# A change to a kernel

A Trainium2 kernel in raw Bass. Each change is traced through the code before it is run; then its result is given, and at the end why.

## The inputs

The reference program's inputs, by name, type and shape:

~~~text
x: float32 [64, 32, 512]
itok_B_0_15: int32 [64]
itok_B_0_31: int32 [64]
itok_Bx16_0_63: int32 [64, 16]
itok_B_207_1644: int32 [64]
L0_cond_weights: float32 [16, 32, 32]
L1_cond_weight: float32 [16, 512, 512]
L2_cond_weights: float32 [32, 32, 32]
L2_cond_biases: float32 [32, 1, 32]
L3_cond_Wq: float32 [4096, 512]
L3_cond_Wk: float32 [1024, 512]
L3_cond_Wv: float32 [1024, 512]
L3_cond_Wo: float32 [512, 4096]
L3_cond_q_norm_w: float32 [128]
L3_cond_k_norm_w: float32 [128]
L3_cond_k_cache: float32 [64, 32, 8, 128]
L3_cond_v_cache: float32 [64, 32, 8, 128]
~~~

## The kernel

This version passes the check below. Parts that the changes do not touch are left out, as marked.

~~~python
from contextlib import ExitStack
import numpy as np
import concourse.bass as bass
import concourse.mybir as mybir
ALU = mybir.AluOpType
ACT = mybir.ActivationFunctionType
F32 = mybir.dt.float32
F32R = mybir.dt.float32r
I32 = mybir.dt.int32
P = 128
B, S, HID = 64, 32, 512
ROWS = B * S
GB = P // S
G = B // GB
IC = HID // P
CONDS, SUBJ = 16, 32
D, HQ, HK = 128, 32, 8
REP = HQ // HK
PAGES, PSIZE, NPP = 64, 32, 16
# ... lines 20 to 25 left out
WV_EARLY = 1 + REP
# ... lines 27 to 34 left out
    exponent = np.arange(0, D, 2, dtype=np.float32) / np.float32(D)
    f = (1.0 / THETA ** exponent.astype(np.float64)).astype(np.float32)
    return np.concatenate([f, f]).reshape(P, 1)
class Alloc:
    def __init__(self, nc, ctx, stage):
        self.nc, self.ctx, self.stage = nc, ctx, stage
    def sb(self, name, shape, dt=F32):
        return self.ctx.enter_context(self.nc.sbuf_tensor(f"{self.stage}_{name}", shape, dt))
    def ps(self, name, cols=512):
        return self.ctx.enter_context(self.nc.psum_tensor(f"{self.stage}_{name}", [P, cols], F32))
    def sem(self, name, n=None):
        if n is None:
            return self.ctx.enter_context(self.nc.semaphore(f"{self.stage}_{name}"))
# ... lines 48 to 364 stand in the diff
    GC = G // RC
    with ExitStack() as ctx:
        a_ = Alloc(nc, ctx, "values")
        wv_nat = a_.sb("wv_nat", [P, HK - WV_EARLY, HID])
        wvt_hi = a_.sb("wvt_hi", [P, IC, KVD], F32R)
        wvt_lo = a_.sb("wvt_lo", [P, IC, KVD], F32R)
        v_out = [a_.sb(f"v_out{u}", [P, GB, HK // GB, D]) for u in range(U)]
        freq_sb = a_.sb("freq", [P, 1])
        wcol = a_.sb("wcol", [P, 4])
        seq_i = a_.sb("seq_i", [P, B], I32)
        seq_f = a_.sb("seq_f", [P, B])
        step_i = a_.sb("step_i", [P, S], I32)
        step_f = a_.sb("step_f", [P, S])
# ... lines 378 to 382 left out
        wv_loaded = a_.sem("wv_loaded")
# ... lines 384 to 397 left out
        block = ctx.enter_context(nc.Block())
# ... lines 399 to 409 left out
        def _(sp):
            for rc in range(RC):
                rows = slice(rc * 512, (rc + 1) * 512)
                sp.dma_start(f32(x3t_lo[:, :, rows]), x3t_dram[:, :, rows]).then_inc(x3t_loaded[rc], 16)
                if rc == 0:
                    load_wv(sp, wv, wv_nat, slice(WV_EARLY, HK), wv_loaded)
            sp.dma_start(seq_i[:], seqlens.rearrange("(o b) -> o b", o=1).to_broadcast([P, B])).then_inc(small_loaded, 16)
            sp.dma_start(pages_i[:], table.rearrange("(o b) n -> o b n", o=1).to_broadcast([P, B, NPP])).then_inc(small_loaded, 16)
# ... lines 418 to 420 left out
            for half in (slice(0, 64), slice(64, P)):
                partner = slice(64 - half.start, P - half.start)
                sp.dma_start(wcol[half, 2:3], qw.rearrange("(p o) -> p o", o=1)[partner]).then_inc(small_loaded, 16)
                sp.dma_start(wcol[half, 3:4], kw.rearrange("(p o) -> p o", o=1)[partner]).then_inc(small_loaded, 16)
            sp.wait_ge(w_ready, WV_EARLY)
            load_head_weights(sp, wq, wk, w_nat, 0, w_nat_loaded)
            with sp.Fori(0, G // U) as i:
                for u in range(U):
                    sp.wait_ge(v_ready[u], (i + 1) * 2)
                    for b in range(GB):
                        sp.dma_start(vn_dram[bass.ds((i * U + u) * GB + b, 1)].rearrange("b q s h d -> s (b q) (h d)"),
                                     v_out[u][b * S:(b + 1) * S].rearrange("s q h d -> s q (h d)")).then_inc(v_stored[u], 16)
            for u in range(U):
                sp.wait_ge(v_stored[u], 16 * GB * (G // U))
            sp.wait_ge(w_nat_loaded, 32)
        @block.gpsimd
        def _(pool):
            nc.gpsimd.iota(step_i[:], pattern=[[1, S]], base=0, channel_multiplier=0).then_inc(iotas, 1)
            pool.wait_ge(iotas, 1)
            for c in range(PPT):
                nc.gpsimd.iota(row_i[c * PSIZE:(c + 1) * PSIZE], pattern=[[1, 1]], base=0,
                               channel_multiplier=1).then_inc(iotas, 1)
            pool.wait_ge(iotas, 1 + PPT)
        @block.tensor
        def _(pe):
            pe.wait_ge(w_ready, HK)
            for g in range(G):
                u, before = g % U, g // U
                if g % GC == 0:
                    pe.wait_ge(x3t_lo_ready, g // GC + 1)
                if g >= U:
                    pe.wait_ge(v_ready[u], before * 2)
                rows = slice(g * P, (g + 1) * P)
                for n in range(2):
                    for c in range(IC):
                        for k, (x, w) in enumerate(((x3t_hi, wvt_hi), (x3t_hi, wvt_lo), (x3t_lo, wvt_hi))):
                            last = nc.tensor.matmul(v_ps[2 * u + n][:], x[:, c, rows], w[:, c, n * 512:(n + 1) * 512],
                                                    start=(c == 0 and k == 0), stop=(c == IC - 1 and k == 2))
                last.then_inc(v_done[u], 1)
        @block.scalar
        def _(act):
            def split_weights(h):
                if h == WV_EARLY:
                    act.wait_ge(wv_loaded, 16)
                nc.scalar.activation(wvt_hi[:, :, h * D:(h + 1) * D], wv_rows(h).rearrange("p (c e) -> p c e", c=IC),
                                     ACT.Copy).then_inc(wv_hi_ready, 1)
            def split_rows(rc):
                rows = slice(rc * 512, (rc + 1) * 512)
                act.wait_ge(x3t_loaded[rc], 16)
                nc.scalar.activation(x3t_hi[:, :, rows], f32(x3t_lo[:, :, rows]), ACT.Copy).then_inc(x3t_hi_ready, 1)
            split_all(split_weights, split_rows)
            def chunk(rc, first):
                for gg in range(GC):
                    u, before = gg % U, rc * (GC // U) + gg // U
                    act.wait_ge(v_done[u], before + 1)
                    if gg >= U or not first:
                        act.wait_ge(v_stored[u], before * (16 * GB))
                    for n in range(2):
                        nc.scalar.activation(v_out[u][:, :, n, :], v_ps[2 * u + n].rearrange("p (q d) -> p q d", q=GB),
                                             ACT.Copy).then_inc(v_ready[u], 1)
# ... lines 481 to 488 left out
        def _(dve):
# ... lines 490 to 494 left out
            def split_rows(rc):
                rows = slice(rc * 512, (rc + 1) * 512)
# ... lines 497 to 512 left out
            shape = [P, B, S]
# ... lines 514 to 527 left out
            for c in range(PPT):
                rows = slice(c * PSIZE, (c + 1) * PSIZE)
# ... lines 530 to 538 left out
def stage_projection(nc, wq, wk, ident, x3t_hi, x3t_lo, rope, w_nat, stat, qt_dram, kn_dram):
    with ExitStack() as ctx:
        a_ = Alloc(nc, ctx, "proj")
# ... lines 542 to 579 left out
        block = ctx.enter_context(nc.Block())
        def heads(engine, head):
# ... lines 582 to 589 left out
        def _(sp):
            def head(h, u, first, last):
                if not last:
                    sp.wait_ge(w_ready, M)
                    sp.wait_ge(w_ready, h * M + M)
                    load_head_weights(sp, wq, wk, w_nat, h + 1, w_loaded)
                for rc in range(RC):
                    sp.wait_ge(rotated, h * TPH + (rc + 1) * M)
                    sp.dma_start(qt_dram[bass.ds(h, 1), :, rc * CB:(rc + 1) * CB, :].rearrange("h d b n -> d (h b n)"),
                                 q_out[rc % 2].rearrange("d b r s -> d (b r s)")).then_inc(q_stored[rc % 2], 16)
                    sp.wait_ge(k_scaled, h * RC + (rc + 1))
                    sp.dma_start(kn_dram[rc * CB:(rc + 1) * CB, :, bass.ds(h, 1), :].rearrange("b d h s -> d b (h s)"),
                                 k_out[rc % 2][:]).then_inc(k_stored[rc % 2], 16)
            heads(sp, head)
            for n in range(2):
                sp.wait_ge(q_stored[n], 16 * HK * (RC // 2))
                sp.wait_ge(k_stored[n], 16 * HK * (RC // 2))
        @block.tensor
        def _(pe):
# ... lines 609 to 641 left out
        def _(act):
# ... lines 643 to 679 left out
        def _(dve):
# ... lines 681 to 733 left out
            qs = stat[:, :, 0:HK]
# ... lines 735 to 738 left out
        def _(pool):
# ... lines 740 to 756 left out
def stage_attention(nc, table, v_cache, ident, stat, v_index, kt, kn_dram, qt_dram, vn_dram, ot_dram):
    N = 2 * HK
    GH = 4
    RING = 8
    PAIRS = B // 2
# ... lines 762 to 772 left out
    with ExitStack() as ctx:
        a_ = Alloc(nc, ctx, "att")
# ... lines 775 to 797 left out
        turn_ps = a_.ps("turn")
# ... lines 799 to 817 left out
        turned = a_.sem("turned")
# ... lines 819 to 826 left out
        block = ctx.enter_context(nc.Block())
        @block.sync
        def _(sp):
            sp.dma_start(pages_sb[:], table.rearrange("(o b) n -> o (b n)", o=1)).then_inc(pages_loaded, 16)
            sp.wait_ge(pages_ready, 1)
            def load_keys(v, b, i, first):
                _, pages = nc.values_load_multi_w_load_instructions(
                    pages_sb[0:1, bass.ds(b * NPP, NPP)], engines=(mybir.EngineType.SP,), min_val=0, max_val=PAGES - 1,
                    skip_runtime_bounds_check_because="VectorE has put every page number between 0 and PAGES - 1")
# ... lines 836 to 848 left out
            def store(v, i):
                sp.wait_ge(pages_loaded, 16)
                sp.wait_ge(o_ready, i * (N // GH) + (v + 1) * (HK // GH))
                sp.dma_start(ot_dram[bass.ds(i * 2 + v, 1)].rearrange("b d h n -> d (b h n)"),
                             heads_out[v].rearrange("d h n -> d (h n)")).then_inc(o_stored[v], 16)
# ... lines 854 to 875 left out
        def _(pool):
            nc.gpsimd.iota(key_no_i[:], pattern=[[1, L]], base=0, channel_multiplier=0).then_inc(iota_done, 1)
            v_rows = v_cache.rearrange("n k h d -> (n k) (h d)")
            def load(v, b, t):
                if t == 0:
                    nc.gpsimd.tensor_copy(v_rows_of[v][:], v_index[:, bass.ds(b, 1), :].rearrange("p b t -> p (b t)")).then_inc(index_ready, 1)
                    pool.lower_val(b + 1)
                    pool.wait_ge(iota_done, 1)
                    pool.wait_ge(index_ready, b + 1)
                nc.gpsimd.indirect_dma_start(
                    values[v][:, t, :], None, v_rows,
                    bass.IndirectOffsetOnAxis(ap=v_rows_of[v][:, t:t + 1], axis=0)).then_inc(v_loaded[v], 16)
            def pair(i, first, last_pair):
                for n in range(N):
# ... lines 890 to 898 left out
                    if n % GH == GH - 1:
                        heads = slice(k - GH + 1, k + 1)
# ... lines 901 to 909 left out
        def _(pe):
# ... lines 911 to 927 left out
            def turn(i, n):
                m = n % N
                back = i if n >= 0 else i - 1
                pe.wait_ge(probs_ready, i * N + (n + 1))
                pe.wait_ge(kept, i * N + n)
                for t in range(PPT):
                    last = nc.tensor.transpose(turn_ps[:, t * P:(t + 1) * P], probs[:, m % RING, t * P:(t + 1) * P], ident[:])
                last.then_inc(turned, 1)
                if m % GH == GH - 1:
                    g = m // GH
                    pe.wait_ge(group_ready, back * (N // GH) + (g + 1))
                    nc.tensor.transpose(new_ps[:, 0:P], new_group[g % 2].rearrange("p h s -> p (h s)"), ident[:]).then_inc(new_turned, 1)
            def weigh(i, n):
# ... lines 941 to 953 left out
                if h % GH == GH - 1:
# ... lines 955 to 957 left out
                    for r in range(GH):
                        rows = slice(r * S, (r + 1) * S)
# ... lines 960 to 977 left out
        def _(act):
# ... lines 979 to 1030 left out
        def _(dve):
# ... lines 1032 to 1098 left out
def stage_output(nc, wo, ident, ot_dram, x3_dram, out):
    STEPS = RC * HK
    GC = 512 // P
    with ExitStack() as ctx:
        a_ = Alloc(nc, ctx, "out")
# ... lines 1104 to 1122 left out
        block = ctx.enter_context(nc.Block())
        @block.sync
        def _(sp):
            def load_wo(v, h):
                sp.dma_start(wo_raw[v][:], wo[bass.ds(h, 1)].rearrange("h p r o -> p (h r) o")).then_inc(wo_loaded[v], 16)
            def load_o(rc, h):
                sp.dma_start(o_raw[h % 2].rearrange("d b r s -> d b (r s)"),
                             ot_dram[bass.ds(rc * CB, CB), :, h, :].rearrange("b d n -> d b n")).then_inc(o_loaded[h % 2], 16)
            def load_x3(rc, g):
                sp.dma_start(y[g % 2][:], x3_dram[bass.ds((rc * GC + g) * P, P)]).then_inc(x3_loaded[g % 2], 16)
# ... lines 1133 to 1147 left out
            def end_chunk(rc, more):
# ... lines 1149 to 1153 left out
                for g in range(GC):
# ... lines 1155 to 1158 left out
                    sp.dma_start(out[bass.ds((rc * GC + g) * P, P)], y[g % 2][:]).then_inc(y_stored[g % 2], 16)
# ... lines 1160 to 1176 left out
        def _(pe):
            def products(rc, h, first):
                pe.wait_ge(o_lo_ready, rc * HK + (h + 1))
                for g in range(GC):
                    if h == 0 and not first:
                        pe.wait_ge(y_ready, (rc - 1) * GC + (g + 1))
                    rows = slice(g * GB, (g + 1) * GB)
# ... lines 1184 to 1198 left out
        def hi_is_free(engine, rc, h, first):
            if h >= 2:
                engine.wait_ge(step_done, rc * (HK - 1) + (h - 1))
            elif not first and h == 1:
                engine.wait_ge(product_done, rc * GC)
            elif not first:
                engine.wait_ge(step_done, rc * (HK - 1))
        @block.scalar
        def _(act):
            def split_weights(h):
                act.wait_ge(wo_loaded[h % 2], 16 * (h // 2) + 16)
                for r in range(REP):
                    nc.scalar.activation(wot_hi[:, h * REP + r, :], wo_raw[h % 2][:, r, :], ACT.Copy).then_inc(w_hi_ready, 1)
            def split(rc, h, first):
                act.wait_ge(o_loaded[h % 2], rc * (8 * HK) + (16 * (h // 2) + 16))
                hi_is_free(act, rc, h, first)
                nc.scalar.activation(o_hi[h % 2][:], o_raw[h % 2].rearrange("d b r s -> d r b s"), ACT.Copy).then_inc(o_hi_ready, 1)
# ... lines 1216 to 1224 left out
        def _(dve):
# ... lines 1226 to 1234 left out
            def finish(rc, g):
# ... lines 1236 to 1238 left out
                nc.vector.tensor_tensor(y[v][:], y_ps[g][:], y[v][:], ALU.add).then_inc(y_ready, 1)
# ... lines 1240 to 1245 left out
                split_weights(h)
                split(0, h)
            split(1, 0)
            chunk(0, True)
            with dve.Fori(1, RC - 1) as rc:
                for h in range(2, HK):
                    split(rc, h)
                split(rc + 1, 0)
                chunk(rc, True)
            for h in range(2, HK):
                split(RC - 1, h)
            chunk(RC - 1, False)
INPUTS = ["x", "itok_B_0_15", "itok_B_0_31", "itok_Bx16_0_63", "itok_B_207_1644", "L0_cond_weights",
# ... lines 1259 to 1264 stand in the diff
    "L3_cond_Wq": lambda a: a.reshape(HK, REP, D, IC, P).transpose(0, 4, 1, 3, 2),
    "L3_cond_Wo": lambda a: a.reshape(HID, HK, REP, D).transpose(1, 3, 2, 0),
}
def program(nc, ins, freq, out):
    (x, cond, subj, table, seqlens, w0, w1, w2, b2, wq, wk, wv, wo, qw, kw, kc, vc) = ins
    def scratch(name, shape):
        return nc.dram_tensor(name, shape, F32, kind="Internal").ap()
    x3_dram = scratch("x3_rows", [ROWS, HID])
    x3t_dram = scratch("x3_cols", [P, IC, ROWS])
    vn_dram = scratch("v_new", [B, GB, S, HK // GB, D])
    kn_dram = scratch("k_new_t", [B, D, HK, S])
    qt_dram = scratch("q_t", [HK, D, B, REP * S])
    ot_dram = scratch("o_t", [B, D, HK, REP * S])
# ... lines 1278 to 1289 stand in the diff
                stage_values(nc, wv, wq, wk, table, seqlens, freq, qw, kw, ident, x3t_hi, x3t_lo, rope, w_nat, stat, v_index,
                             x3t_dram, vn_dram)
                stage_projection(nc, wq, wk, ident, x3t_hi, x3t_lo, rope, w_nat, stat, qt_dram, kn_dram)
            stage_attention(nc, table, vc, ident, stat, v_index, kc, kn_dram, qt_dram, vn_dram, ot_dram)
        stage_output(nc, wo, ident, ot_dram, x3_dram, out.rearrange("b s t -> (b s) t"))
def kernel(**inputs):
    import concourse.bacc as bacc
    from concourse.bass_utils import run_bass_kernel_spmd
    nc = bacc.Bacc("TRN2", target_bir_lowering=False, num_devices=1)
    arrays, ins = {}, []
    for name in INPUTS:
        a = np.asarray(inputs[name])
        if name in LAYOUTS:
# ... lines 1303 to 1305 left out
        ins.append(nc.dram_tensor(name, a.shape, mybir.dt.from_np(a.dtype), kind="ExternalInput").ap())
# ... lines 1307 to 1312 left out
~~~

## The check

Each version is built for the chip and then run in the instruction-level simulator with its race detector on. The run must end, and the outputs must be finite and agree with the reference within bounds. A version can fail by a data race, a semaphore race, a deadlock, NaN or inf, wrong values, a read of memory that it has not written, or a refusal by the build. The simulator fills memory that was never written with NaN and refuses most reads of bytes that still belong to an earlier tile.

## Change 1, to the kernel above

~~~diff
--- before.py
+++ after.py
@@ -48,317 +48,346 @@
         return [self.ctx.enter_context(self.nc.semaphore(f"{self.stage}_{name}{i}")) for i in range(n)]
 def f32(ap):
     return ap.bitcast(F32)
-def stage_prep(nc, weight1, cond, subj, w0, w2, bias2, ident, adapters, tables):
-    cond_sb, subj_sb, w0_all, w2_all, bias_rows = tables
-    R = 4
+def load_wv(sp, wv, tile, heads, loaded):
+    sp.dma_start(tile[:], wv.rearrange("p h c e -> p h (c e)")[:, heads]).then_inc(loaded, 16)
+def stage_front(nc, x, weight1, cond, subj, w0, w2, bias2, wv, ident, w_nat, x3_dram, x3t_dram):
+    QUADS = G // 4
+    PAIRS = G // 2
+    UNITS = IC * QUADS
+    HB = 2 * GB
+    QB = 2 * HB
+    QR = 4 * P
+    CH = 4
+    CA = CONDS // CH
+    XR = 4
+    BY_POOL = ((0,), (HB - 1,))
+    BY_ACT = ((1, 2, 3), (4, 5, 6))
+    BY_DVE = ((4, 5, 6, 7), (0, 1, 2, 3))
     with ExitStack() as ctx:
-        a_ = Alloc(nc, ctx, "prep")
-        natural = [a_.sb(f"natural{r}", [P, IC, HID]) for r in range(R)]
-        turned = [a_.ps(f"turned{c}") for c in range(IC)]
+        a_ = Alloc(nc, ctx, "front")
+        cond_sb = a_.sb("cond_ids", [1, B], I32)
+        subj_sb = a_.sb("subj_ids", [1, B], I32)
+        w0_all = a_.sb("w0_all", [P, CONDS, S])
+        w2_all = a_.sb("w2_all", [P, SUBJ, S])
+        bias_all = a_.sb("bias_all", [P, SUBJ])
+        eye = a_.sb("eye", [P, S])
+        quadrant = a_.sb("quadrant", [P, GB])
+        diag0 = a_.sb("diag0", [P, G, P])
+        diag2 = a_.sb("diag2", [P, G, P])
+        bias = a_.sb("bias", [P, G])
+        xin = [a_.sb(f"xin{r}", [P, 2, HID]) for r in range(XR)]
+        x1t = a_.sb("x1t", [P, IC, ROWS])
+        adapters = [a_.sb(f"adapters{v}", [P, CONDS, IC, P]) for v in range(2)]
+        slots = [a_.sb(f"slots{h}", [P, HB, IC, P]) for h in range(2)]
+        x2 = [a_.sb(f"x2_{v}", [P, 4, P]) for v in range(2)]
+        x3 = [a_.sb(f"x3_{v}", [P, 4, P]) for v in range(2)]
+        x3t = [a_.sb(f"x3t{v}", [P, QR]) for v in range(2)]
+        x1_ps = [a_.ps(f"x1_{n}") for n in range(2)]
+        l1_ps = [a_.ps(f"l1_{v}") for v in range(2)]
+        l2_ps = [a_.ps(f"l2_{v}") for v in range(2)]
+        turn_ps = [a_.ps(f"turn{v}") for v in range(2)]
+        ids_loaded = a_.sem("ids_loaded")
+        ids_ready = a_.sem("ids_ready")
+        w0_loaded = a_.sem("w0_loaded")
+        w2_loaded = a_.sem("w2_loaded")
+        x_loaded = a_.sem("x_loaded", XR)
+        adapters_loaded = [a_.sem(f"adapters_loaded{v}", CH) for v in range(2)]
         ident_steps = a_.sem("ident_steps")
-        loaded = a_.sem("loaded", R)
-        tables_loaded = a_.sem("tables_loaded")
-        transposed = a_.sem("transposed")
-        evacuated = a_.sem("evacuated", IC)
+        diag_zero = a_.sem("diag_zero")
+        eye_ready = a_.sem("eye_ready")
+        w0_ready = a_.sem("w0_ready")
+        w2_ready = a_.sem("w2_ready")
+        diag0_ready = a_.sem("diag0_ready")
+        diag2_ready = a_.sem("diag2_ready")
+        bias_ready = a_.sem("bias_ready")
+        ones_added = a_.sem("ones_added")
+        x1_done = a_.sem("x1_done", 2)
+        x1_kept = a_.sem("x1_kept", 2)
+        slots_by_dve = a_.sem("slots_by_dve")
+        slots_by_act = a_.sem("slots_by_act")
+        slots_by_pool = a_.sem("slots_by_pool")
+        l1_halves = a_.sem("l1_halves")
+        x2_kept = a_.sem("x2_kept")
+        l2_done = a_.sem("l2_done")
+        x3_kept = a_.sem("x3_kept")
+        x3_turned = a_.sem("x3_turned")
+        x3t_kept = a_.sem("x3t_kept")
+        x3_stored = a_.sem("x3_stored", 2)
+        x3t_stored = a_.sem("x3t_stored", 2)
+        wv_loaded = a_.sem("wv_loaded")
         block = ctx.enter_context(nc.Block())
-        def load(sp, r, a):
-            sp.dma_start(natural[r][:], weight1[bass.ds(a, 1)].rearrange(
-                "a (oc p) i -> p (a oc) i", p=P)).then_inc(loaded[r], 16)
+        def numbers(table, etype, first, count, most):
+            _, ids = nc.values_load_multi_w_load_instructions(
+                table[0:1, first:first + count], engines=(etype,), min_val=0, max_val=most - 1,
+                skip_runtime_bounds_check_because="VectorE has put every number between 0 and the table's last row")
+            return ids
+        def fill(copy, done, ids, k, h, batches):
+            for a, b in zip(ids, batches):
+                copy(slots[h][:, b].rearrange("p c o -> p (c o)"),
+                     adapters[k // QUADS % 2][:, bass.ds(a, 1)].rearrange("p a c o -> p (a c o)")).then_inc(done, 1)
+        def may_fill(engine, k, h):
+            if k % QUADS == 0 and h == 0:
+                engine.wait_ge(ones_added, (k // QUADS + 1) * CH)
+            if k:
+                engine.wait_ge(l1_halves, (k - 1) * 2 + h + 1)
         @block.sync
         def _(sp):
-            for r in range(R):
-                load(sp, r, r)
-            with sp.Fori(0, CONDS // R - 1) as i:
-                for r in range(R):
-                    sp.wait_ge(transposed, (i * R + (r + 1)) * IC)
-                    load(sp, r, i * R + (r + R))
-            sp.dma_start(cond_sb[:], cond.rearrange("(o b) -> o b", o=1)).then_inc(tables_loaded, 16)
-            sp.dma_start(subj_sb[:], subj.rearrange("(o b) -> o b", o=1)).then_inc(tables_loaded, 16)
-            for q in range(GB):
-                sp.dma_start(w0_all[q * S:(q + 1) * S], w0.rearrange("n c d -> c n d")).then_inc(tables_loaded, 16)
-                sp.dma_start(w2_all[q * S:(q + 1) * S], w2.rearrange("n c d -> c n d")).then_inc(tables_loaded, 16)
-                sp.dma_start(bias_rows[:, q, :], bias2.rearrange("n o d -> n (o d)")).then_inc(tables_loaded, 16)
-            sp.wait_ge(tables_loaded, 16 * (2 + 3 * GB))
+            def load_x(p):
+                if p >= XR:
+                    for n in range(2):
+                        sp.wait_ge(x1_done[n], p - XR + 1)
+                sp.dma_start(xin[p % XR][:], x.rearrange("b s t -> (b s) t")[p * 2 * P:(p + 1) * 2 * P].rearrange("(g p) t -> p g t", p=P)
+                             ).then_inc(x_loaded[p % XR], 16)
+            def load_adapters(q):
+                if q >= 2:
+                    sp.wait_ge(slots_by_dve, (q - 1) * QUADS * 8)
+                    sp.wait_ge(slots_by_act, (q - 1) * QUADS * 6)
+                    sp.wait_ge(slots_by_pool, (q - 1) * QUADS * 2)
+                for j in range(CH):
+                    sp.dma_start(adapters[q % 2][:, j * CA:(j + 1) * CA].rearrange("p a c o -> p (a c o)"),
+                                 weight1[q, :, j * CA:(j + 1) * CA].rearrange("p a c o -> p (a c o)")).then_inc(adapters_loaded[q % 2][j], 16)
+            def store(k):
+                q, Q = divmod(k, QUADS)
+                rows = slice(Q * QR, (Q + 1) * QR)
+                sp.wait_ge(x3_kept, k + 1)
+                sp.dma_start(x3_dram[rows].rearrange("(g p) t -> p g t", p=P)[:, :, q * P:(q + 1) * P], x3[k % 2][:]).then_inc(x3_stored[k % 2], 16)
+                sp.wait_ge(x3t_kept, k + 1)
+                sp.dma_start(x3t_dram[:, q, rows], x3t[k % 2][:]).then_inc(x3t_stored[k % 2], 16)
+            sp.dma_start(cond_sb[:], cond.rearrange("(o b) -> o b", o=1)).then_inc(ids_loaded, 16)
+            sp.dma_start(subj_sb[:], subj.rearrange("(o b) -> o b", o=1)).then_inc(ids_loaded, 16)
+            sp.dma_start(w0_all.rearrange("p n d -> p (n d)"), w0).then_inc(w0_loaded, 16)
+            for p in range(2):
+                load_x(p)
+            load_adapters(0)
+            sp.dma_start(w2_all.rearrange("p n d -> p (n d)"), w2).then_inc(w2_loaded, 16)
+            sp.dma_start(bias_all[:], bias2).then_inc(w2_loaded, 16)
+            for p in range(2, XR):
+                load_x(p)
+            load_adapters(1)
+            for p in range(XR, PAIRS):
+                load_x(p)
+            for k in range(UNITS):
+                store(k)
+                if k == 2:
+                    load_adapters(2)
+                if k == 4:
+                    load_wv(sp, wv, w_nat, slice(0, WV_EARLY), wv_loaded)
+                if k == 6:
+                    load_adapters(3)
+            for v in range(2):
+                sp.wait_ge(x3_stored[v], 16 * (UNITS // 2))
+                sp.wait_ge(x3t_stored[v], 16 * (UNITS // 2))
+            sp.wait_ge(wv_loaded, 16)
         @block.gpsimd
         def _(pool):
+            copy = nc.gpsimd.tensor_copy
+            def maps2(Q):
+                subs = numbers(subj_sb, mybir.EngineType.Pool, Q * QB, QB, SUBJ)
+                for g in range(4):
+                    for b in range(GB):
+                        last = nc.gpsimd.tensor_tensor(diag2[:, Q * 4 + g, b * S:(b + 1) * S],
+                                                       w2_all[:, bass.ds(subs[g * GB + b], 1), :].rearrange("p n d -> p (n d)"),
+                                                       quadrant[:, b:b + 1].to_broadcast([P, S]), ALU.mult)
+                    last.then_inc(diag2_ready, 1)
+            def add_ones(q):
+                for j in range(CH):
+                    pool.wait_ge(adapters_loaded[q % 2][j], 16 * (q // 2) + 16)
+                    part = adapters[q % 2][:, j * CA:(j + 1) * CA, q, :]
+                    nc.gpsimd.tensor_tensor(part, part, ident[:].unsqueeze(1).to_broadcast([P, CA, P]), ALU.add).then_inc(ones_added, 1)
+            def fills(k):
+                for h in range(2):
+                    ids = numbers(cond_sb, mybir.EngineType.Pool, k % QUADS * QB + h * HB + BY_POOL[h][0], 1, CONDS)
+                    may_fill(pool, k, h)
+                    fill(copy, slots_by_pool, ids, k, h, BY_POOL[h])
             nc.gpsimd.memset(ident[:], 0.0).then_inc(ident_steps, 1)
             pool.wait_ge(ident_steps, 1)
             nc.gpsimd.affine_select(out=ident[:], in_=ident[:], compare_op=ALU.not_equal, fill=1.0,
                                     base=0, pattern=[[-1, P]], channel_multiplier=1).then_inc(ident_steps, 1)
-        @block.tensor
-        def _(pe):
-            pe.wait_ge(ident_steps, 2)
-            def adapters_of(i, first):
-                for r in range(R):
-                    pe.wait_ge(loaded[r], i * 16 + 16)
-                    for c in range(IC):
-                        if r or not first:
-                            pe.wait_ge(evacuated[c], i * R + r)
-                        for oc in range(IC):
-                            last = nc.tensor.transpose(turned[c][:, oc * P:(oc + 1) * P],
-                                                       natural[r][:, oc, c * P:(c + 1) * P], ident[:])
-                        last.then_inc(transposed, 1)
-            adapters_of(0, True)
-            with pe.Fori(1, CONDS // R) as i:
-                adapters_of(i, False)
+            nc.gpsimd.memset(diag0[:], 0.0).then_inc(diag_zero, 1)
+            pool.wait_ge(ident_steps, 2)
+            pool.wait_ge(ids_ready, 2)
+            add_ones(0)
+            fills(0)
+            pool.wait_ge(w2_ready, 2)
+            maps2(0)
+            for k in range(UNITS):
+                if k + 1 < UNITS:
+                    fills(k + 1)
+                if k + 1 < QUADS:
+                    maps2(k + 1)
+                if k % QUADS == 2 and k // QUADS + 1 < IC:
+                    add_ones(k // QUADS + 1)
         @block.vector
         def _(dve):
-            with dve.Fori(0, CONDS) as a:
-                for c in (0, 2):
-                    dve.wait_ge(transposed, a * IC + (c + 1))
-                    nc.vector.tensor_copy(adapters[:, bass.ds(a * IC + c, 1), :].rearrange("p a o -> p (a o)"),
-                                          turned[c][:]).then_inc(evacuated[c], 1)
-        @block.scalar
-        def _(act):
-            with act.Fori(0, CONDS) as a:
-                for c in (1, 3):
-                    act.wait_ge(transposed, a * IC + (c + 1))
-                    nc.scalar.activation(adapters[:, bass.ds(a * IC + c, 1), :].rearrange("p a o -> p (a o)"),
-                                         turned[c][:], ACT.Copy).then_inc(evacuated[c], 1)
-def load_wv(sp, wv, tile, heads, loaded):
-    sp.dma_start(tile[:], wv.rearrange("p h c e -> p h (c e)")[:, heads]).then_inc(loaded, 16)
-def stage_maps(nc, x, wv, ident, adapters, tables, w_nat, x3_dram, x3t_dram):
-    HALF = IC // 2
-    with ExitStack() as ctx:
-        a_ = Alloc(nc, ctx, "maps")
-        cond_sb, subj_sb, w0_all, w2_all, bias_rows = tables
-        bias_all = a_.sb("bias_all", [P, SUBJ])
-        diag0 = [a_.sb(f"diag0_{u}", [P, P]) for u in range(2)]
-        diag2 = [a_.sb(f"diag2_{u}", [P, P]) for u in range(2)]
-        bias = [a_.sb(f"bias{u}", [P, 1]) for u in range(2)]
-        slots = a_.sb("slots", [P, GB, IC, HID])
-        xin = [a_.sb(f"xin{u}", [P, HID]) for u in range(2)]
-        x12 = [a_.sb(f"x12_{u}", [P, HID]) for u in range(2)]
-        x1t = [a_.sb(f"x1t{u}", [P, IC, P]) for u in range(2)]
-        x3 = [a_.sb(f"x3_{u}", [P, HID]) for u in range(2)]
-        x3t = [a_.sb(f"x3t{u}", [P, IC, P]) for u in range(2)]
-        l0_ps, l1_ps, l2_ps = (a_.ps(f"l{n}") for n in range(3))
-        x1t_ps = a_.ps("x1t_bank")
-        x3t_ps = a_.ps("x3t_bank")
-        bias_ps = a_.ps("bias_turned")
-        bias_steps = a_.sem("bias_steps")
-        diag_zero = a_.sem("diag_zero")
-        diag0_ready = a_.sem("diag0_ready")
-        diag2_ready = a_.sem("diag2_ready")
-        xin_loaded = a_.sem("xin_loaded", 2)
-        l0_done = a_.sem("l0_done")
-        x1_ready = a_.sem("x1_ready")
-        x1_turned = a_.sem("x1_turned")
-        x1t_ready = a_.sem("x1t_ready")
-        slots_by_dve = a_.sem("slots_by_dve")
-        slots_by_act = a_.sem("slots_by_act")
-        l1_halves = a_.sem("l1_halves")
-        x2_ready = a_.sem("x2_ready")
-        l2_done = a_.sem("l2_done")
-        x3_ready = a_.sem("x3_ready")
-        x3_turned = a_.sem("x3_turned")
-        x3t_ready = a_.sem("x3t_ready")
-        x3_stored = a_.sem("x3_stored", 2)
-        wv_loaded = a_.sem("wv_loaded")
-        block = ctx.enter_context(nc.Block())
-        x_rows = x.rearrange("b s t -> (b s) t")
-        def groups(engine, step):
-            for i in range(2):
-                for u in range(2):
-                    step(i, u, i == 0 and u == 0, False)
-            with engine.Fori(2, G // 2 - 1) as i:
-                for u in range(2):
-                    step(i, u, False, False)
-            for u in range(2):
-                step(G // 2 - 1, u, False, u == 1)
-        @block.sync
-        def _(sp):
-            for u in range(2):
-                sp.dma_start(xin[u][:], x_rows[u * P:(u + 1) * P]).then_inc(xin_loaded[u], 16)
-            load_wv(sp, wv, w_nat, slice(0, WV_EARLY), wv_loaded)
-            sp.wait_ge(wv_loaded, 16)
-            def store_x3(i, u):
-                g = i * 2 + u
-                sp.wait_ge(wv_loaded, 16)
-                sp.wait_ge(x3_ready, g + 1)
-                sp.dma_start(x3_dram[bass.ds(g * P, P)], x3[u % 2][:]).then_inc(x3_stored[u % 2], 16)
-                sp.wait_ge(wv_loaded, 16)
-                sp.wait_ge(x3t_ready, g + 1)
-                sp.dma_start(x3t_dram[:, :, bass.ds(g * P, P)], x3t[u % 2][:]).then_inc(x3_stored[u % 2], 16)
-            def step(i, u, first, last, last_pair=False):
-                g = i * 2 + u
-                if not last_pair:
-                    sp.wait_ge(wv_loaded, 16)
-                    sp.wait_ge(x1_ready, g + 1)
-                    sp.dma_start(xin[u][:], x_rows[bass.ds((g + 2) * P, P)]).then_inc(xin_loaded[u], 16)
-                if not first:
-                    store_x3(i, u - 1)
-            for u in range(2):
-                step(0, u, u == 0, False)
-            with sp.Fori(1, G // 2 - 1) as i:
-                for u in range(2):
-                    step(i, u, False, False)
-            for u in range(2):
-                step(G // 2 - 1, u, False, u == 1, True)
-            store_x3(G // 2, -1)
-            for u in range(2):
-                sp.wait_ge(x3_stored[u], 16 * G)
-        @block.gpsimd
-        def _(pool):
-            for t in (diag0[0], diag0[1], diag2[0], diag2[1]):
-                nc.gpsimd.memset(t[:], 0.0).then_inc(diag_zero, 1)
-            pool.wait_ge(diag_zero, 4)
-            pool.wait_ge(bias_steps, 2)
-            def diagonals(i, u, first):
-                g = i * 2 + u
-                _, ids = nc.values_load_multi_w_load_instructions(
-                    cond_sb[0:1, bass.ds(g * GB, GB)], engines=(mybir.EngineType.Pool,), min_val=0, max_val=CONDS - 1)
-                _, subs = nc.values_load_multi_w_load_instructions(
-                    subj_sb[0:1, bass.ds(g * GB, GB)], engines=(mybir.EngineType.Pool,), min_val=0, max_val=SUBJ - 1)
-                if not first:
-                    pool.wait_ge(l0_done, g - 1)
-                for q in range(GB):
-                    rows = slice(q * S, (q + 1) * S)
-                    last = nc.gpsimd.tensor_copy(diag0[u][rows, q * S:(q + 1) * S],
-                                                 w0_all[rows, bass.ds(ids[q], 1), :].rearrange("p n d -> p (n d)"))
-                last.then_inc(diag0_ready, 1)
-                if not first:
-                    pool.wait_ge(x3_ready, g - 1)
-                for q in range(GB):
-                    rows = slice(q * S, (q + 1) * S)
-                    nc.gpsimd.tensor_copy(diag2[u][rows, q * S:(q + 1) * S],
-                                          w2_all[rows, bass.ds(subs[q], 1), :].rearrange("p n d -> p (n d)"))
-                    last = nc.gpsimd.tensor_copy(bias[u][rows, :], bias_all[rows, bass.ds(subs[q], 1)])
-                last.then_inc(diag2_ready, 1)
-            for u in range(2):
-                diagonals(0, u, True)
-            with pool.Fori(1, G // 2) as i:
-                for u in range(2):
-                    diagonals(i, u, False)
-        def adapters_of(etype, g, qs):
-            _, ids = nc.values_load_multi_w_load_instructions(
-                cond_sb[0:1, bass.ds(g * GB + qs[0], len(qs))], engines=(etype,), min_val=0, max_val=CONDS - 1)
-            return zip(ids, qs)
-        def fill_slots(copy, done, ids, half):
-            for a, q in ids:
-                copy(slots[:, q, half * HALF:(half + 1) * HALF].rearrange("p c o -> p (c o)"),
-                     adapters[:, bass.ds(a * IC + half * HALF, HALF), :].rearrange("p c o -> p (c o)")).then_inc(done, 1)
-        @block.vector
-        def _(dve):
-            dve.wait_ge(bias_steps, 1)
-            nc.vector.tensor_copy(bias_all[:], bias_ps[:, 0:SUBJ]).then_inc(bias_steps, 1)
             copy = nc.vector.tensor_copy
-            def add_x(i, u, first):
-                g = i * 2 + u
-                dve.wait_ge(l0_done, g + 1)
-                dve.wait_ge(xin_loaded[u % 2], i * 16 + (16 if u < 2 else 32))
-                if not first:
-                    dve.wait_ge(x3_ready, g - 1)
-                nc.vector.tensor_tensor(x12[u % 2][:], l0_ps[:], xin[u % 2][:], ALU.add).then_inc(x1_ready, 1)
-            def add_layer2(i, u):
-                v = u % 2
-                dve.wait_ge(l2_done, i * 2 + (u + 1))
-                dve.wait_ge(x3_stored[v], i * 32 if u >= 0 else (i - 1) * 32)
-                nc.vector.scalar_tensor_tensor(x3[v][:], l2_ps[:], bias[v][:, 0:1], x12[v][:],
-                                               ALU.add, ALU.add).then_inc(x3_ready, 1)
-            def step(i, u, first, last):
-                g = i * 2 + u
-                if not first:
-                    add_layer2(i, u - 1)
-                if not last:
-                    add_x(i, u + 1, first)
-                    ids = list(adapters_of(mybir.EngineType.DVE, g + 1, (0, 1)))
-                    dve.wait_ge(l1_halves, g * 2 + 1)
-                    fill_slots(copy, slots_by_dve, ids, 0)
-                dve.wait_ge(l1_halves, g * 2 + 2)
-                dve.wait_ge(x1_ready, g + 1)
-                nc.vector.tensor_tensor(x12[u][:], l1_ps[:], x12[u][:], ALU.add).then_inc(x2_ready, 1)
-                if not last:
-                    fill_slots(copy, slots_by_dve, ids, 1)
-            ids = list(adapters_of(mybir.EngineType.DVE, 0, (0, 1)))
-            for half in range(2):
-                fill_slots(copy, slots_by_dve, ids, half)
-            add_x(0, 0, True)
-            groups(dve, step)
-            add_layer2(G // 2, -1)
+            def maps0(Q):
+                ids = numbers(cond_sb, mybir.EngineType.DVE, Q * QB, QB, CONDS)
+                for g in range(4):
+                    for b in range(GB):
+                        rows = slice(b * S, (b + 1) * S)
+                        last = copy(diag0[rows, Q * 4 + g, b * S:(b + 1) * S],
+                                    w0_all[rows, bass.ds(ids[g * GB + b], 1), :].rearrange("p n d -> p (n d)"))
+                    last.then_inc(diag0_ready, 1)
+            def biases(Q):
+                subs = numbers(subj_sb, mybir.EngineType.DVE, Q * QB, QB, SUBJ)
+                for g in range(4):
+                    for b in range(GB):
+                        rows = slice(b * S, (b + 1) * S)
+                        last = copy(bias[rows, Q * 4 + g:Q * 4 + g + 1], bias_all[rows, bass.ds(subs[g * GB + b], 1)])
+                last.then_inc(bias_ready, 1)
+            def keep_x1(p):
+                dve.wait_ge(x1_done[0], p + 1)
+                copy(x1t[:, 0:2, p * 2 * P:(p + 1) * 2 * P], x1_ps[0].rearrange("p (c r) -> p c r", c=2)).then_inc(x1_kept[0], 1)
+            def add_bias(k):
+                Q = k % QUADS
+                dve.wait_ge(l2_done, k + 1)
+                if k >= 2:
+                    dve.wait_ge(x3_turned, k - 1)
+                    dve.wait_ge(x3_stored[k % 2], 16 * (k // 2))
+                if k < QUADS:
+                    dve.wait_ge(bias_ready, Q + 1)
+                nc.vector.tensor_tensor(x3[k % 2][:], l2_ps[k % 2].rearrange("p (g o) -> p g o", g=4),
+                                        bias[:, Q * 4:(Q + 1) * 4].unsqueeze(2).to_broadcast([P, 4, P]), ALU.add).then_inc(x3_kept, 1)
+            def fills(k):
+                ids = numbers(cond_sb, mybir.EngineType.DVE, k % QUADS * QB + BY_DVE[0][0], 8, CONDS)
+                for h in range(2):
+                    may_fill(dve, k, h)
+                    fill(copy, slots_by_dve, ids[4 * h:4 * h + 4], k, h, BY_DVE[h])
+            dve.wait_ge(ids_loaded, 32)
+            nc.vector.tensor_scalar(cond_sb[:], cond_sb[:], 0, CONDS - 1, ALU.max, ALU.min).then_inc(ids_ready, 1)
+            nc.vector.tensor_scalar(subj_sb[:], subj_sb[:], 0, SUBJ - 1, ALU.max, ALU.min).then_inc(ids_ready, 1)
+            dve.wait_ge(ident_steps, 2)
+            for b in range(GB):
+                rows = slice(b * S, (b + 1) * S)
+                last = copy(eye[rows, :], ident[rows, b * S:(b + 1) * S])
+            last.then_inc(eye_ready, 1)
+            dve.wait_ge(eye_ready, 1)
+            dve.wait_ge(w0_loaded, 16)
+            nc.vector.tensor_tensor(w0_all[:], w0_all[:], eye[:].unsqueeze(1).to_broadcast([P, CONDS, S]), ALU.add).then_inc(w0_ready, 1)
+            dve.wait_ge(diag_zero, 1)
+            dve.wait_ge(w0_ready, 1)
+            dve.wait_ge(ids_ready, 2)
+            maps0(0)
+            for p in range(2):
+                keep_x1(p)
+            for Q in range(1, QUADS):
+                maps0(Q)
+            fills(0)
+            nc.vector.tensor_reduce(quadrant[:], ident.rearrange("p (b c) -> p b c", b=GB), mybir.AxisListType.X, ALU.add).then_inc(w2_ready, 1)
+            dve.wait_ge(w2_loaded, 32)
+            nc.vector.tensor_tensor(w2_all[:], w2_all[:], eye[:].unsqueeze(1).to_broadcast([P, SUBJ, S]), ALU.add).then_inc(w2_ready, 1)
+            for Q in range(QUADS):
+                biases(Q)
+            for k in range(UNITS):
+                if k + 1 < UNITS:
+                    fills(k + 1)
+                if k + 1 < QUADS:
+                    for p in range(2 * k + 2, 2 * k + 4):
+                        keep_x1(p)
+                if k:
+                    add_bias(k - 1)
+            add_bias(UNITS - 1)
         @block.scalar
         def _(act):
             def copy(out, in_):
                 return nc.scalar.activation(out, in_, ACT.Copy)
-            def keep_x1t(i, u):
-                act.wait_ge(x1_turned, i * 2 + (u + 1))
-                copy(x1t[u % 2].rearrange("p c r -> p (c r)"), x1t_ps[:]).then_inc(x1t_ready, 1)
-            def keep_x3t(i, u):
-                v = u % 2
-                act.wait_ge(x3_turned, i * 2 + (u + 1))
-                act.wait_ge(x3_stored[v], i * 32 if u >= 0 else (i - 1) * 32)
-                copy(x3t[v].rearrange("p c r -> p (c r)"), x3t_ps[:]).then_inc(x3t_ready, 1)
-            def step(i, u, first, last):
-                g = i * 2 + u
-                if not last:
-                    ids = list(adapters_of(mybir.EngineType.Activation, g + 1, (2, 3)))
-                    act.wait_ge(l1_halves, g * 2 + 1)
-                    fill_slots(copy, slots_by_act, ids, 0)
-                if not first:
-                    keep_x3t(i, u - 1)
-                if not last:
-                    keep_x1t(i, u + 1)
-                    act.wait_ge(l1_halves, g * 2 + 2)
-                    fill_slots(copy, slots_by_act, ids, 1)
-            ids = list(adapters_of(mybir.EngineType.Activation, 0, (2, 3)))
-            for half in range(2):
-                fill_slots(copy, slots_by_act, ids, half)
-            keep_x1t(0, 0)
-            groups(act, step)
-            keep_x3t(G // 2, -1)
+            def keep_x1(p):
+                act.wait_ge(x1_done[1], p + 1)
+                copy(x1t[:, 2:4, p * 2 * P:(p + 1) * 2 * P], x1_ps[1].rearrange("p (c r) -> p c r", c=2)).then_inc(x1_kept[1], 1)
+            def keep_x2(k):
+                act.wait_ge(l1_halves, 2 * k + 2)
+                if k >= 2:
+                    act.wait_ge(l2_done, k - 1)
+                copy(x2[k % 2].rearrange("p g o -> p (g o)"), l1_ps[k % 2][:]).then_inc(x2_kept, 1)
+            def keep_x3t(k):
+                act.wait_ge(x3_turned, k + 1)
+                if k >= 2:
+                    act.wait_ge(x3t_stored[k % 2], 16 * (k // 2))
+                copy(x3t[k % 2][:], turn_ps[k % 2][:]).then_inc(x3t_kept, 1)
+            def fills(k):
+                ids = [numbers(cond_sb, mybir.EngineType.Activation, k % QUADS * QB + h * HB + BY_ACT[h][0], 3, CONDS) for h in range(2)]
+                for h in range(2):
+                    may_fill(act, k, h)
+                    fill(copy, slots_by_act, ids[h], k, h, BY_ACT[h])
+            for p in range(2):
+                keep_x1(p)
+            act.wait_ge(ids_ready, 2)
+            fills(0)
+            for k in range(UNITS):
+                if k + 1 < UNITS:
+                    fills(k + 1)
+                if k + 1 < QUADS:
+                    for p in range(2 * k + 2, 2 * k + 4):
+                        keep_x1(p)
+                keep_x2(k)
+                if k >= 2:
+                    keep_x3t(k - 2)
+            for k in range(UNITS - 2, UNITS):
+                keep_x3t(k)
         @block.tensor
         def _(pe):
-            nc.tensor.transpose(bias_ps[:, 0:SUBJ], bias_rows.rearrange("n q d -> n (q d)"),
-                                ident[0:SUBJ, 0:SUBJ]).then_inc(bias_steps, 1)
-            pe.wait_ge(bias_steps, 2)
-            def turn(bank, rows, done):
-                for c in range(IC):
-                    last = nc.tensor.transpose(bank[:, c * P:(c + 1) * P], rows[:, c * P:(c + 1) * P], ident[:])
-                last.then_inc(done, 1)
-            def layer0(i, u):
-                g = i * 2 + u
-                pe.wait_ge(diag0_ready, g + 1)
-                pe.wait_ge(xin_loaded[u % 2], i * 16 + (16 if u < 2 else 32))
-                pe.wait_ge(x1_ready, g)
-                nc.tensor.matmul(l0_ps[:], diag0[u % 2][:], xin[u % 2][:], start=True, stop=True).then_inc(l0_done, 1)
-            def layer1(g, u, half):
-                for filled in (slots_by_dve, slots_by_act):
-                    pe.wait_ge(filled, g * 4 + (half * 2 + 2))
-                for c in range(half * HALF, (half + 1) * HALF):
-                    for q in range(GB):
-                        last = nc.tensor.matmul(l1_ps[q * S:(q + 1) * S, :], x1t[u][:, c, q * S:(q + 1) * S],
-                                                slots[:, q, c, :], start=(c == 0), stop=(c == IC - 1))
-                last.then_inc(l1_halves, 1)
-            def turn_x1(i, u):
-                g = i * 2 + u
-                pe.wait_ge(x1_ready, g + 1)
-                pe.wait_ge(x1t_ready, g)
-                turn(x1t_ps, x12[u % 2], x1_turned)
-            def turn_x3(i, u):
-                g = i * 2 + u
-                pe.wait_ge(x3_ready, g + 1)
-                pe.wait_ge(x3t_ready, g)
-                turn(x3t_ps, x3[u % 2], x3_turned)
-            def step(i, u, first, last):
-                g = i * 2 + u
-                if not last:
-                    layer0(i, u + 1)
-                pe.wait_ge(x1t_ready, g + 1)
-                pe.wait_ge(x2_ready, g)
-                layer1(g, u, 0)
-                if not first:
-                    turn_x3(i, u - 1)
-                layer1(g, u, 1)
-                if not last:
-                    turn_x1(i, u + 1)
-                pe.wait_ge(x2_ready, g + 1)
-                pe.wait_ge(diag2_ready, g + 1)
-                pe.wait_ge(x3_ready, g)
-                nc.tensor.matmul(l2_ps[:], diag2[u][:], x12[u][:], start=True, stop=True).then_inc(l2_done, 1)
-            layer0(0, 0)
-            turn_x1(0, 0)
-            groups(pe, step)
-            turn_x3(G // 2, -1)
+            def layer0(p):
+                pe.wait_ge(x_loaded[p % XR], 16 * (p // XR) + 16)
+                pe.wait_ge(diag0_ready, 2 * p + 2)
+                for n in range(2):
+                    if p:
+                        pe.wait_ge(x1_kept[n], p)
+                    for c in range(2 * n, 2 * n + 2):
+                        for g in range(2):
+                            at = (c % 2) * 2 * P + g * P
+                            last = nc.tensor.matmul(x1_ps[n][:, at:at + P], xin[p % XR][:, g, c * P:(c + 1) * P], diag0[:, 2 * p + g, :],
+                                                    start=True, stop=True)
+                    last.then_inc(x1_done[n], 1)
+            def layer1(k):
+                Q = k % QUADS
+                if k >= 2:
+                    pe.wait_ge(x2_kept, k - 1)
+                for h in range(2):
+                    if k < QUADS:
+                        for n in range(2):
+                            pe.wait_ge(x1_kept[n], 2 * Q + h + 1)
+                    pe.wait_ge(slots_by_dve, (2 * k + h + 1) * 4)
+                    pe.wait_ge(slots_by_act, (2 * k + h + 1) * 3)
+                    pe.wait_ge(slots_by_pool, 2 * k + h + 1)
+                    for g in range(2 * h, 2 * h + 2):
+                        for c in range(IC):
+                            for b in range(GB):
+                                at = (Q * 4 + g) * P + b * S
+                                last = nc.tensor.matmul(l1_ps[k % 2][b * S:(b + 1) * S, g * P:(g + 1) * P], x1t[:, c, at:at + S],
+                                                        slots[h][:, (g % 2) * GB + b, c, :], start=(c == 0), stop=(c == IC - 1))
+                    last.then_inc(l1_halves, 1)
+            def layer2(k):
+                Q = k % QUADS
+                pe.wait_ge(x2_kept, k + 1)
+                if k < QUADS:
+                    pe.wait_ge(diag2_ready, 4 * Q + 4)
+                if k >= 2:
+                    pe.wait_ge(x3_kept, k - 1)
+                for g in range(4):
+                    last = nc.tensor.matmul(l2_ps[k % 2][:, g * P:(g + 1) * P], diag2[:, 4 * Q + g, :], x2[k % 2][:, g, :],
+                                            start=True, stop=True)
+                last.then_inc(l2_done, 1)
+            def turn(k):
+                pe.wait_ge(x3_kept, k + 1)
+                if k >= 2:
+                    pe.wait_ge(x3t_kept, k - 1)
+                for g in range(4):
+                    last = nc.tensor.transpose(turn_ps[k % 2][:, g * P:(g + 1) * P], x3[k % 2][:, g, :], ident[:])
+                last.then_inc(x3_turned, 1)
+            for p in range(2):
+                layer0(p)
+            for k in range(UNITS):
+                layer1(k)
+                if k + 1 < QUADS:
+                    for p in range(2 * k + 2, 2 * k + 4):
+                        layer0(p)
+                if k >= 1:
+                    layer2(k - 1)
+                if k >= 2:
+                    turn(k - 2)
+            layer2(UNITS - 1)
+            turn(UNITS - 2)
+            turn(UNITS - 1)
 def stage_values(nc, wv, wq, wk, table, seqlens, freq, qw, kw, ident, x3t_hi, x3t_lo, rope, w_nat, stat, v_index,
                  x3t_dram, vn_dram):
     U = 2
@@ -1259,6 +1288,10 @@
           "L1_cond_weight", "L2_cond_weights", "L2_cond_biases", "L3_cond_Wq", "L3_cond_Wk", "L3_cond_Wv",
           "L3_cond_Wo", "L3_cond_q_norm_w", "L3_cond_k_norm_w", "L3_cond_k_cache", "L3_cond_v_cache"]
 LAYOUTS = {
+    "L0_cond_weights": lambda a: np.tile(a.transpose(1, 0, 2).reshape(S, CONDS * S), (GB, 1)),
+    "L1_cond_weight": lambda a: a.reshape(CONDS, IC, P, IC, P).transpose(1, 4, 0, 3, 2),
+    "L2_cond_weights": lambda a: np.tile(a.transpose(1, 0, 2).reshape(S, SUBJ * S), (GB, 1)),
+    "L2_cond_biases": lambda a: np.tile(a.reshape(SUBJ, S).T, (GB, 1)),
     "L3_cond_k_cache": lambda a: a.transpose(0, 3, 2, 1),
     "L3_cond_Wv": lambda a: a.reshape(HK, D, IC, P).transpose(3, 0, 2, 1),
     "L3_cond_Wk": lambda a: a.reshape(HK, D, IC, P).transpose(0, 3, 2, 1),
@@ -1278,12 +1311,7 @@
     with ExitStack() as ctx:
         ident = ctx.enter_context(nc.sbuf_tensor("ident", [P, P], F32))
         w_nat = ctx.enter_context(nc.sbuf_tensor("w_nat", [P, 1 + REP, HID], F32))
-        with nc.sbuf_tensor("adapters", [P, CONDS * IC, HID], F32) as adapters, ExitStack() as ctx_tables:
-            tables = [ctx_tables.enter_context(nc.sbuf_tensor(name, shape, dt)) for name, shape, dt in (
-                ("cond_ids", [1, B], I32), ("subj_ids", [1, B], I32), ("w0_all", [P, CONDS, S], F32),
-                ("w2_all", [P, SUBJ, S], F32), ("bias_rows", [SUBJ, GB, S], F32))]
-            stage_prep(nc, w1, cond, subj, w0, w2, b2, ident, adapters, tables)
-            stage_maps(nc, x, wv, ident, adapters, tables, w_nat, x3_dram, x3t_dram)
+        stage_front(nc, x, w1, cond, subj, w0, w2, b2, wv, ident, w_nat, x3_dram, x3t_dram)
         with nc.sbuf_tensor("stat", [P, B, HK + 1], F32) as stat, nc.sbuf_tensor("v_index", [P, B, PPT], I32) as v_index:
             with (nc.sbuf_tensor("x3t_hi", [P, IC, ROWS], F32R) as x3t_hi, nc.sbuf_tensor("x3t_lo", [P, IC, ROWS], F32R) as x3t_lo,
                   nc.sbuf_tensor("rope", [P, 4, ROWS], F32) as rope):
~~~

### Trace

1. The hunks in order.
 - Hunk 1 merges `stage_prep` and `stage_maps` into `stage_front`. It works in 16 units k = (q, Q): output chunk q = k // 4, row quad Q = k % 4. It adds tables, `diag0`, `diag2`, `x1t`, two `adapters`, two `slots`, double-buffered `x2`, `x3`, `x3t`, eight PSUM banks and about 45 semaphores.
 - Hunk 2 adds four host layouts (L0, L1, L2 weights and L2 biases).
 - Hunk 3 drops the outer `adapters` and tables and calls `stage_front`.

2. Is there space? Bytes per partition:
 - ids 512, `w0_all` 2048, `w2_all` 4096, `bias_all` 128, `eye` 128, `quadrant` 16, `bias` 64;
 - diagonals 16384, `xin` 16384, `x1t` 32768, `adapters` 65536, `slots` 32768;
 - `x2`, `x3`, `x3t` 12288 together.

 That is 183120; `ident` 512 and `w_nat` 10240 give 193872, or 189.3 KiB. The Trainium skill's SBUF page leaves about 208 KiB usable. PSUM uses 2+2+2+2 = 8 banks, exactly the eight that exist.

3. Do layouts and arithmetic agree?
 - L1 becomes (oc, i, a, ic, o), so `weight1[q, :, j*CA:(j+1)*CA]` is [i, 4, ic, o], matching `adapters`. `add_ones` adds `ident` where ic == q, giving the residual.
 - L0 and L2 become [c, n*d] tiled four times, so `w0_all` and `w2_all` plus `eye` hold W + I on each 32-row block.
 - Layer 0 computes `xin`.T @ `diag0`, which is x1 transposed; `at = (c % 2) * 2 * P + g * P` matches the unpacking `"p (c r) -> p c r", c=2`.
 - Bias becomes [o, n] tiled. Store slices `q * P` and `rows` match (q, Q).

 The values agree.

4. Are all bytes written before reading? `diag0` is memset by GpSimd, and VectorE waits `diag_zero`. `diag2` has no memset, but each group writes four 32-column blocks over all 128 partitions, with `quadrant[:, b:b+1]` zeroing the others. `quadrant` and `w2_all` are covered by `pool.wait_ge(w2_ready, 2)`, both increments coming from VectorE in order. `bias` is covered by `bias_ready`, `eye` by `eye_ready`, clamped ids by `ids_ready` 2 on all three readers. `bias_all` sits under `w2_loaded` 32, the full total of its two DMAs. Nothing unwritten is read.

5. Do the fills cover every slot? Half 0: GpSimd 0, ScalarE 1-3, VectorE 4-7. Half 1: VectorE 0-3, ScalarE 4-6, GpSimd 7. VectorE loads eight ids from offset 4, namely 4..11; `ids[4:8]` are 8..11, half 1's batches 0..3. ScalarE starts at 1 and 12, GpSimd at 0 and 15. `layer1` waits 4, 3 and 1 per half: k=0,h=0 gives 4/3/1; k=7,h=1 gives 64/48/16; k=15,h=1 gives 128/96/32, the totals.

6. Can a fill overwrite slots in use? For k=1, `may_fill` waits `l1_halves` 1 and 2, unit 0's halves; for k=15 it waits 29 and 30. Each half is released by the last matmul reading it, and TensorE completes matmuls in order. Closed.

7. Can adapters be reloaded early? `load_adapters(2)` waits 32/24/8, all of units 0..3; `load_adapters(3)` waits 64/48/16, through unit 7. `add_ones` waits 16 for q=0,1 and 32 for q=2,3 on one semaphore per buffer and part, so no two loads in flight share one. Unit 4's fill waits `ones_added` 8, unit 12's waits 16. The parts of other c are ordered too, as `add_ones` follows the load.

8. PSUM accumulation. In `layer1`, four b groups are open together, each in its own 32-partition quadrant. The Trainium skill's PSUM page says `first_mm` clears the bank over only the quadrants written, and groups in different quadrants are independent. The next g starts after the previous g's c=3, so cleared bits harm no open sum; data stays. `x1_ps` and `l2_ps` hold single complete matmuls per column block.

9. Bank handovers. `l1_ps[k % 2]` at k=2 waits `x2_kept` 1; ScalarE reads only after `2 * k + 2` halves. `l2_ps` at k=2 waits `x3_kept` 1. `turn_ps` waits `x3t_kept` 1. `x1_ps[n]` waits `x1_kept[n]` p; bank 0 belongs to VectorE and bank 1 to ScalarE. No bank is shared by two engines at once.

10. SBUF handovers. `x2` at k=2 waits `l2_done` 1. `x3` at k=2 waits `x3_turned` 1 and `x3_stored[0]` 16; at k=15, 14 and 112 (seven earlier stores of parity 1). `x3t` likewise. `xin` reload p=4 waits both `x1_done` at 1. `x1t` for unit Q, half h waits `2Q+h+1` from both writers, for pair 2Q+h; later units reread it unchanged.

11. Deadlock at the start? SP issues ids, w0, x pairs 0 and 1, and adapters 0 without a wait. `maps0(0)` lifts `diag0_ready` to 4, so pairs 0 and 1 run, with `keep_x1` of both engines between. GpSimd needs only adapters 0 and ids for `fills(0)`. SP blocks at pair 7 until `x1_done` 4, from `layer0(3)` after `layer1(0)`; that needs `fills(0)` and pair 3, already issued.

12. Deadlock at k=1? PE does `layer1(1)`, `layer0(4)`, `layer0(5)`, `layer2(0)`. VectorE does `fills(2)`, keeps pairs 4 and 5, then `add_bias(0)`; ScalarE keeps the same pairs before `keep_x2(1)`. `layer2(0)` needs `x2_kept` 1 from ScalarE's k=0 and `diag2_ready` 4 from `maps2(0)`. Orders agree.

13. The middle: GpSimd at k=6 waits adapters 2, issued after `store(2)`, which needs `keep_x3t(2)` at ScalarE k=4 and `turn(2)` at PE k=4. These need unit 5 fills at most, already past GpSimd. At k=10 it waits adapters 3 after `store(6)`, needing work through k=8 and unit 9 fills. No cycle. The last trips: `turn(13)` in the loop, then `layer2(15)`, `turn(14)`, `turn(15)`; ScalarE ends with `keep_x3t` 14 and 15, VectorE with `add_bias(15)`, and SP's final totals are 16 * 8.

14. Legality. GpSimd operands are all SBUF. `add_bias` has one PSUM input. VectorE's paired SBUF inputs all start at partition 0, so the different-quadrant hang does not arise. DMA touches no PSUM. Sixteen ids per register load also appear in the passing `load_keys`; register pressure otherwise belongs to the builder. `wv` into `w_nat` is waited at SP's end.

15. No fault is found. The riskiest new access is the reload of `adapters[q % 2]` under three engines' copies; `sp.wait_ge(slots_by_pool, (q - 1) * QUADS * 2)` and its two neighbours close it. The forecast is a pass, with residual doubt over builder limits in the long unrolled code.

Verdict before the run: it passes the check (chance of passing: 85 in 100).

### Result

The version passed the check. It also gave the right result on a Trainium2 chip.

## Why change 1 passed

A near version failed with a data race:

~~~text
RaceCondition: Serialization hazard (Pool instruction with Q7 core 2 reading SBUF partitions 32-47 then Pool instruction with Q7 core 0 reading SBUF partitions 32-47): the earlier instruction is Pool instruction #15 and engine Pool is only synchronized with Pool instructions through #13 when the current instruction issues; two Q7 cores both reading, or both writing, the same 16 SBUF partitions at the same time can corrupt data and hang the Pool engine (seen on trn2 hardware). Make the Pool engine wait for the earlier instruction's completion before it issues the current one.
Earlier instruction:
[cut]
~~~

From that version to this one:

~~~diff
--- before.py
+++ after.py
@@ -72,4 +72,5 @@
         bias_all = a_.sb("bias_all", [P, SUBJ])
         eye = a_.sb("eye", [P, S])
+        quadrant = a_.sb("quadrant", [P, GB])
         diag0 = a_.sb("diag0", [P, G, P])
         diag2 = a_.sb("diag2", [P, G, P])
@@ -185,7 +186,7 @@
                 for g in range(4):
                     for b in range(GB):
-                        rows = slice(b * S, (b + 1) * S)
-                        last = copy(diag2[rows, Q * 4 + g, b * S:(b + 1) * S],
-                                    w2_all[rows, bass.ds(subs[g * GB + b], 1), :].rearrange("p n d -> p (n d)"))
+                        last = nc.gpsimd.tensor_tensor(diag2[:, Q * 4 + g, b * S:(b + 1) * S],
+                                                       w2_all[:, bass.ds(subs[g * GB + b], 1), :].rearrange("p n d -> p (n d)"),
+                                                       quadrant[:, b:b + 1].to_broadcast([P, S]), ALU.mult)
                     last.then_inc(diag2_ready, 1)
             def add_ones(q):
@@ -204,11 +205,9 @@
                                     base=0, pattern=[[-1, P]], channel_multiplier=1).then_inc(ident_steps, 1)
             nc.gpsimd.memset(diag0[:], 0.0).then_inc(diag_zero, 1)
-            nc.gpsimd.memset(diag2[:], 0.0).then_inc(diag_zero, 1)
             pool.wait_ge(ident_steps, 2)
             pool.wait_ge(ids_ready, 2)
             add_ones(0)
             fills(0)
-            pool.wait_ge(diag_zero, 2)
-            pool.wait_ge(w2_ready, 1)
+            pool.wait_ge(w2_ready, 2)
             maps2(0)
             for k in range(UNITS):
@@ -275,4 +274,5 @@
                 maps0(Q)
             fills(0)
+            nc.vector.tensor_reduce(quadrant[:], ident.rearrange("p (b c) -> p b c", b=GB), mybir.AxisListType.X, ALU.add).then_inc(w2_ready, 1)
             dve.wait_ge(w2_loaded, 32)
             nc.vector.tensor_tensor(w2_all[:], w2_all[:], eye[:].unsqueeze(1).to_broadcast([P, SUBJ, S]), ALU.add).then_inc(w2_ready, 1)
~~~

The easiest place to break was `maps2` on the Pool engine. The near version copied 32-row slices, `rows = slice(b * S, (b + 1) * S)`, next to Pool instructions over all 128 partitions.

Q7 cores are counted from an operand's start partition. In a full-range read, core 2 reads partitions 32-47; in the copy starting at 32, core 0 reads them. The message reports exactly that pair, and says the engine was synchronized only through #13 while the earlier instruction was #15. Which instruction #15 is stays unnamed; likely a full-range read just before, such as a copy of `fills(0)`. The waits on `w2_ready` and `diag_zero` do not cover it.

The passing version reads `w2_all[:, bass.ds(subs[g * GB + b], 1), :]` and `quadrant[:, b:b + 1]` from partition 0 and writes `diag2[:, Q * 4 + g, b * S:(b + 1) * S]`, so each core keeps the same partitions in every Pool compute instruction of `stage_front`. `quadrant` zeroes the other rows; `pool.wait_ge(w2_ready, 2)` orders its making.

The deciding rule, two cores both reading or both writing the same 16 partitions, comes from the message. The kernel before the change also had 32-row Pool copies in `diagonals`; those copies all moved 32 rows, giving each partition one core, and `pool.wait_ge(diag_zero, 4)` closed the full-range memsets.

The trace in hindsight. The passing result was reached without the main risk. Step 4 followed `diag2`, `quadrant` and `pool.wait_ge(w2_ready, 2)` for unwritten bytes and found them covered. Step 14 checked GpSimd only with "GpSimd operands are all SBUF" and did not ask which Q7 core serves which partitions across neighbouring Pool instructions. Step 15 instead named the reload of `adapters[q % 2]` as the riskiest access; its waits of 32, 24 and 8 for the third chunk recount correctly.

The result settles the builder doubt left by steps 14 and 15, register pressure and the long unrolled code: the version was built, passed the check, and gave the right result on a chip.

To carry over. When work moves onto the Pool engine or its row slices change, compare the start partitions of neighbouring Pool instructions. If the same 16 partitions fall to different Q7 cores, look for a wait on the earlier instruction's completion, even where both only read.
